# Causal linear attention followed by a top-p routed mixture of experts

A Trainium2 kernel in raw Bass, and a series of changes to it. Each change is traced through the code, then its result is given.

The kernel first handles 4096 tokens in eight blocks of 512: it normalises them, projects queries, keys and values, forms masked scores, and accumulates attention outputs in the PSUM banks `O[0]` and `O[1]`. Each engine runs its own program, split into `first_half` and, on every engine but the sync engine, `second_half` per block and interleaved across neighbouring blocks, and counting semaphores such as `s_ok`, `on_ok`, `qk_ok` and `y_ok` order every hand-over between engines. The tensor engine fills the banks `A`, `S` and `O`, the scalar and vector engines read them out, the GpSimd engine does elementwise work and issues indirect DMAs, and the sync engine issues the plain loads and stores. The blocks also compute top-p routing, so that a second phase can run each expert over tiles of 256 gathered tokens and add the weighted rows into `out`. Buffers made with `sb2` for that phase reuse the memory of the `sb1` buffers of the first.

## The inputs

The reference program's inputs, by name, type and shape:

~~~text
L0_attn_x: float32 [16, 256, 256]
L0_attn_wq: float32 [256, 256]
L0_attn_wk: float32 [256, 256]
L0_attn_wv: float32 [256, 256]
L0_attn_wo: float32 [256, 256]
L0_attn_fq1_w: float32 [16, 16]
L0_attn_fq1_b: float32 [16]
L0_attn_fq2_w: float32 [16, 16]
L0_attn_fq2_b: float32 [16]
L0_attn_fk1_w: float32 [16, 16]
L0_attn_fk1_b: float32 [16]
L0_attn_fk2_w: float32 [16, 16]
L0_attn_fk2_b: float32 [16]
L0_attn_norm_w: float32 [16]
L0_ffn_router_w: float32 [8, 256]
L0_ffn_gate_w: float32 [8, 512, 256]
L0_ffn_up_w: float32 [8, 512, 256]
L0_ffn_down_w: float32 [8, 256, 512]
~~~

## The kernel

This version passes the check below. Parts that the changes do not touch are left out, as marked.

~~~python
from contextlib import ExitStack
import concourse.bass as bass
from concourse import mybir
from concourse.alu_op_type import AluOpType as ALU
F32 = mybir.dt.float32
F32R = mybir.dt.float32r
BF16 = mybir.dt.bfloat16
I32 = mybir.dt.int32
U32 = mybir.dt.uint32
ACT = mybir.ActivationFunctionType
X_AXIS = mybir.AxisListType.X
P = 128
NT = 4096
D = 256
KC = D // P
BLK = 512
NBLK = NT // BLK
TT = BLK // P
DK = 16
HH = P // DK
PAIRS = HH // 2
NE = 8
NI = 512
IC = NI // P
TOP_P = 0.9
LN_EPS = 1e-5
RMS_EPS = 1e-5
AUG = D + NE
FT = 256
SUB = FT // P
MAX_TILES = NT // FT
WE = KC * NI * 2 + IC * D
PIECES = 4
PW = WE // PIECES
NGROUP = 2 * 2 * PAIRS
NS = 8
LAG = 2
DMA = 16
def pair(p):
    g = p % 2 * 2
    return p // 4, p // 2 % 2, (g, g + 1)
class Chain:
    def __init__(self, eng, sem, base=None):
        self.eng, self.sem, self.base, self.n = eng, sem, base, 0
    def link(self, ins):
        ins.then_inc(self.sem, 1)
        self.n += 1
        self.eng.wait_ge(self.sem, self.n if self.base is None else self.base + self.n)
class TileCounts:
# ... lines 50 to 55 left out
    def load_next(self, e):
        n = self.eng.value_load(self.n_tiles[0:1, bass.ds(e, 1)], min_val=1, max_val=MAX_TILES)
        self.eng.reg_mov(self.following, n)
    def now(self):
        return self.eng.snap(self.present, min_val=1, max_val=MAX_TILES)
    def step(self):
        self.eng.reg_mov(self.present, self.following)
def build(nc, x, wqk_nat, small, wvr, wo, wffn, out):
    ctx = ExitStack()
    with ctx:
        def sb(name, shape, dt=F32):
            return ctx.enter_context(nc.sbuf_tensor(name, shape, dt))
        def ps(name, shape, dt=F32):
            return ctx.enter_context(nc.psum_tensor(name, shape, dt))
        def sem(name):
            return ctx.enter_context(nc.semaphore(name))
        x_blk = x.rearrange("(s t p) d -> s p t d", t=TT, p=P)
        out_blk = out.rearrange("(s t p) d -> s p t d", t=TT, p=P)
        table = nc.dram_tensor("gather_table", [NT, AUG], F32, kind="Internal").ap()
# ... lines 75 to 91 left out
        wqk_lo = sb("wqk_lo", [P, 4, KC, D], F32R)
        wvr_hi = sb("wvr_hi", [P, KC, AUG], F32R)
        wvr_lo = sb("wvr_lo", [P, KC, AUG], F32R)
        wo_hi = sb("wo_hi", [P, KC, D], F32R)
        wo_lo = sb("wo_lo", [P, KC, D], F32R)
        feat = sb("feat", [P, 4, P])
        w_raw = sb("w_raw", [P, WE])
        w_hi = [sb("w_hi0", [P, WE], F32R)]
        w_lo = [sb("w_lo0", [P, WE], F32R)]
        base = sb("base", [P, TT + 1, NE])
        from_end = sb("from_end", [P, TT])
        tile_no = sb("tile_no", [P, TT])
        idx_acc = sb("idx_acc", [P, NE, 2, NT // P])
        idx_all = sb("idx_all", [P, NE * (NT // P)], U32)
        n_tiles = sb("n_tiles", [1, NE + 1], I32)
        ybuf = sb("ybuf", [P, SUB, D])
        s_idx = sb("s_idx", [P, SUB], U32)
        ph1 = ExitStack()
        def sb1(name, shape, dt=F32):
            return ph1.enter_context(nc.sbuf_tensor(name, shape, dt))
        xa = sb1("xa", [P, TT, D])
        stats = sb1("stats", [P, TT, 6])
        mv = sb1("mv", [P, TT, 2])
        rstd_x = sb1("rstd_x", [P, TT])
        var_eps = sb1("var_eps", [P, TT])
        newton = sb1("newton", [P, TT])
        ln_x = sb1("ln_x", [P, TT])
        ln_o = sb1("ln_o", [P, 2, BLK])
        slot_i = sb1("slot_i", [P, TT, NE], I32)
        lo_i = sb1("lo_i", [P, TT, NE], I32)
        xna = sb1("xna", [P, TT, AUG])
        xT_hi = sb1("xT_hi", [P, KC, BLK], F32R)
# ... lines 124 to 152 left out
        slot_lo = sb1("slot_lo", [P, TT, NE])
        slot_hi = sb1("slot_hi", [P, TT, NE])
        oh_lo = sb1("oh_lo", [P, TT * NE, P], BF16)
        oh_hi = sb1("oh_hi", [P, TT * NE, NT // P])
        oh_rhs = sb1("oh_rhs", [P, TT * NE, 2, NT // P], BF16)
        ph1.close()
        ph2 = ctx.enter_context(ExitStack())
        def sb2(name, shape, dt=F32):
            return ph2.enter_context(nc.sbuf_tensor(name, shape, dt))
        w_hi.append(sb2("w_hi1", [P, WE], F32R))
        w_lo.append(sb2("w_lo1", [P, WE], F32R))
        idx_f = sb2("idx_f", [P, NE, NT // P])
        cnt_i = sb2("cnt_i", [1, NE], I32)
        xg = sb2("xg", [P, SUB, AUG])
        g_idx = sb2("g_idx", [P, SUB], U32)
        gT_hi = sb2("gT_hi", [P, KC, FT], F32R)
        gT_lo = sb2("gT_lo", [P, KC, FT], F32R)
        sg = sb2("sg", [P, IC, FT])
        h = sb2("h", [P, IC, FT])
        h_hi = sb2("h_hi", [P, IC, FT], F32R)
        h_lo = sb2("h_lo", [P, IC, FT], F32R)
        w_tok = sb2("w_tok", [P, (NE * MAX_TILES + 1) * SUB * NE])
        A = [ps(f"A{i}", [P, 512]) for i in range(4)]
        S = [ps(f"S{i}", [P, 512]) for i in range(2)]
        k_banks = [(A[0], A[2]), (A[3], A[0])]
        q_banks = [(A[1], A[3]), (A[2], A[1])]
        values_banks = [A[0], A[1], A[2], A[3]]
        kt_banks = [A[0], A[3]]
        wo_banks = [A[2], A[1]]
        rank_bank = idx_bank = A[0]
        ms_bank = A[1]
        xt_banks = [A[2], A[0]]
        scores_banks = S
        O = [ps(f"O{i}", [P, 512]) for i in range(2)]
        names = ("small_in vo_in natural masks counts feat_ok fused_ps fused_ok split_ok setup_dve setup_act "
                 "x_in xn_ok xt_ps xhi_ok xlo_ok lg_ok proj_ps t2_ok qk_ok v_ps v_ok kf_ok kt_ps kt_ok kv_ps kv_ok "
                 "s_ps s_ok pv_ps sq_ok ms_ps ro_ok var_ok rs0_ok ln_x_ok ln_o_ok on_ok onhi_ok onlo_ok wo_ps xr_in yout_free y_ok "
                 "ls_ok ex_ok sel_ok rank_ps rank_ok slot_ok lo_ok oh_ok idx_ps idx_ok w_ok table_in "
                 "dve_step pool_step tab_ok w_in wsplit "
                 "gathered xg_free ghi_ok glo_ok gu_ps silu_ok h_free hhi_ok hlo_ok y_ps ya_ok yd_ok "
                 "wt_ok scattered pool_gate dve_gate pe_gate act_gate whi_ok")
        sems = {n: sem(n) for n in names.split()}
        (small_in, vo_in, natural, masks, counts, feat_ok, fused_ps, fused_ok, split_ok, setup_dve, setup_act,
         x_in, xn_ok, xt_ps, xhi_ok, xlo_ok, lg_ok, proj_ps, t2_ok, qk_ok, v_ps, v_ok, kf_ok, kt_ps, kt_ok, kv_ps, kv_ok,
         s_ps, s_ok, pv_ps, sq_ok, ms_ps, ro_ok, var_ok, rs0_ok, ln_x_ok, ln_o_ok, on_ok, onhi_ok, onlo_ok, wo_ps, xr_in, yout_free, y_ok,
         ls_ok, ex_ok, sel_ok, rank_ps, rank_ok, slot_ok, lo_ok, oh_ok, idx_ps, idx_ok, w_ok, table_in,
         dve_step, pool_step, tab_ok, w_in, wsplit,
         gathered, xg_free, ghi_ok, glo_ok, gu_ps, silu_ok, h_free, hhi_ok, hlo_ok, y_ps, ya_ok, yd_ok,
         wt_ok, scattered, pool_gate, dve_gate, pe_gate, act_gate, whi_ok) = [sems[n] for n in names.split()]
        nat = w_raw[:, 0:2 * KC * D].rearrange("p (m c k) -> p m c k", m=2, c=KC)
        wvr_raw = w_raw[:, 2 * KC * D:2 * KC * D + KC * AUG].rearrange("p (c k) -> p c k", c=KC)
        wo_raw = w_raw[:, 2 * KC * D + KC * AUG:3 * KC * D + KC * AUG].rearrange("p (c k) -> p c k", c=KC)
        down0 = 2 * KC * NI
        def bank_gu(ic):
            return (A[1], A[2], A[3], S[0])[ic]
        block = ctx.enter_context(nc.Block())
        @block.sync
        def _(sp):
            sp.dma_start(xa[:, :, :], x_blk[0]).then_inc(x_in, DMA)
            sp.dma_start(smalls[:, :], small).then_inc(small_in, DMA)
            sp.dma_start(nat, wqk_nat).then_inc(natural, DMA)
            sp.dma_start(wvr_raw, wvr).then_inc(vo_in, DMA)
            sp.dma_start(wo_raw, wo).then_inc(vo_in, DMA)
            sp.wait_ge(split_ok, 2)
            sp.dma_start(w_raw[:, :], wffn[0]).then_inc(w_in, DMA)
            sp.wait_ge(xn_ok, 1)
            sp.dma_start(xa[:, :, :], x_blk[1]).then_inc(x_in, DMA)
            def first_half(s, first, more):
                if not first:
                    sp.wait_ge(y_ok, 2 * s)
                    sp.dma_start(xr[:, :, :], x_blk[s - 1]).then_inc(xr_in, DMA)
                sp.wait_ge(w_ok, s + 1)
                sp.dma_start(table_blk[s], xna[:, :, :]).then_inc(table_in, DMA)
                if not first:
                    sp.wait_ge(y_ok, 2 * s + 2)
                    sp.dma_start(out_blk[s - 1], yout[:, :, :]).then_inc(yout_free, DMA)
                if more:
                    sp.wait_ge(xn_ok, s + 2)
                    sp.dma_start(xa[:, :, :], x_blk[s + 2]).then_inc(x_in, DMA)
            def next_weights(e):
                sp.wait_ge(wsplit, PIECES * e)
                sp.dma_start(w_raw[:, :], wffn[e]).then_inc(w_in, DMA)
            first_half(0, True, True)
            with sp.Fori(0, NBLK - 3) as s:
                first_half(s + 1, False, True)
            first_half(NBLK - 2, False, False)
            first_half(NBLK - 1, False, False)
            sp.wait_ge(y_ok, 2 * NBLK)
            sp.dma_start(xr[:, :, :], x_blk[NBLK - 1]).then_inc(xr_in, DMA)
            next_weights(1)
            sp.wait_ge(y_ok, 2 * NBLK + 2)
            sp.dma_start(out_blk[NBLK - 1], yout[:, :, :]).then_inc(yout_free, DMA)
            for e in range(2, NE):
                next_weights(e)
        @block.gpsimd
        def _(pool):
            g = nc.gpsimd
            g.memset(ident[:, :], 0.0).then_inc(pool_step, 1)
            g.memset(head_mask[:, :, :], 1.0).then_inc(pool_step, 1)
            g.memset(causal[:, :], 1.0).then_inc(pool_step, 1)
            g.memset(before[:, :], 1.0).then_inc(pool_step, 1)
            g.memset(lower_e[:, :, :], 1.0).then_inc(pool_step, 1)
            pool.wait_ge(pool_step, 5)
            g.affine_select(out=ident[:, :], in_=ident[:, :], compare_op=ALU.not_equal, fill=1.0,
                            base=0, pattern=[[-1, P]], channel_multiplier=1).then_inc(pool_step, 1)
            g.affine_select(out=head_mask[:, :, :], in_=head_mask[:, :, :], compare_op=ALU.is_ge, fill=0.0,
                            base=0, pattern=[[-DK, HH], [0, DK]], channel_multiplier=1).then_inc(pool_step, 1)
            g.affine_select(out=causal[:, :], in_=causal[:, :], compare_op=ALU.is_ge, fill=0.0,
# ... lines 261 to 285 left out
            def first_keys(s, half):
                pool.wait_ge(qk_ok, 6 * s + (2, 6)[half])
                first = [kz[:, half, par, :].rearrange("p (b c m) -> p b c m", b=2, c=2)[:, :, 0, :]
                         for par in range(2)]
                g.tensor_tensor(kf[:, half, :, :], first[0], first[1], ALU.add).then_inc(kf_ok, 1)
            def outputs_low(s, half):
                pool.wait_ge(onhi_ok, 2 * s + half + 1)
                g.tensor_tensor(on_lo[:, half, :], on[:, half, :], on_hi[:, half, :].bitcast(F32),
                                ALU.subtract).then_inc(onlo_ok, 1)
            def low_piece(par, c0):
                whi = w_hi[par][:, bass.ds(c0, PW)]
                g.tensor_tensor(w_lo[par][:, bass.ds(c0, PW)], w_raw[:, bass.ds(c0, PW)], whi.bitcast(F32),
                                ALU.subtract).then_inc(wsplit, 1)
            def add_rows():
                for sub in range(SUB):
                    pool.indirect_dma_start(
                        out=out, out_offset=bass.IndirectOffsetOnAxis(ap=s_idx[:, sub:sub + 1], axis=0),
                        in_=ybuf[:, sub, :], in_offset=None, compute_op=ALU.add).then_inc(scattered, DMA)
            def add_zeros(n):
                if n == 0:
                    pool.wait_ge(xn_ok, NBLK)
                    pool.wait_ge(yout_free, 2 * DMA)
                    g.iota(s_idx[:, :], pattern=[[P, SUB]], base=0, channel_multiplier=1).then_inc(pool_step, 1)
                    g.memset(ybuf[:, :, :], 0.0).then_inc(pool_step, 1)
                    pool.wait_ge(pool_step, 13)
                else:
                    pool.wait_ge(scattered, n * (SUB * DMA))
                add_rows()
            def first_half(s, first, last):
                if not first:
                    outputs_low(s - 1, 1)
                first_keys(s, 1)
                if last:
                    for piece in range(PIECES):
                        pool.wait_ge(whi_ok, piece + 1)
                        low_piece(0, piece * PW)
                    add_zeros(0)
            def second_half(s, last):
                if not last:
                    first_keys(s + 1, 0)
                outputs_low(s, 0)
# ... lines 327 to 339 left out
            def link(ins):
                ins.then_inc(pool_step, 1)
                pool.wait_ge(pool_step, pool.snap(step) + 1)
                pool.reg_add(step, step, 1)
                pool.sem_inc(pool_gate, 1)
            pool.wait_ge(tab_ok, 1)
            pool.wait_ge(table_in, DMA * NBLK)
            done = pool.alloc_register("tiles_done")
            col1 = pool.alloc_register("col1")
# ... lines 349 to 363 left out
            def scatter():
# ... lines 365 to 367 left out
                pool.wait_ge(yd_ok, n + 1)
                pool.wait_ge(scattered, (n + 1) * (SUB * DMA))
                pool.sem_inc(pool_gate, 1)
                link(g.tensor_copy(s_idx[:, :], idx_all[:, bass.ds(pool.snap(col2, min_val=0, max_val=NE * (NT // P) - SUB), SUB)]))
# ... lines 372 to 413 left out
            pool.reg_add(done, done, 1)
            pool.wait_ge(scattered, (pool.snap(done) + 1) * (SUB * DMA))
        @block.scalar
        def _(act):
            a = nc.scalar
            a.preload_act_table_set("natural_log_exp_and_others")
            def token_rstd(s):
                act.wait_ge(var_ok, s + 1)
                a.activation(ln_x[:, :], var_eps[:, :], ACT.Ln).then_inc(ln_x_ok, 1)
                act.wait_ge(ln_x_ok, s + 1)
                a.activation(rstd_x[:, :], ln_x[:, :], ACT.Exp, scale=-0.5).then_inc(rs0_ok, 1)
            def head_rstd(s, half):
                act.wait_ge(ms_ps, 2 * s + half + 1)
                a.activation(ln_o[:, half, :], ms_bank[:, :], ACT.Ln, bias=eps[:, 0:1]).then_inc(ln_o_ok, 1)
                act.wait_ge(ln_o_ok, 2 * s + half + 1)
                a.activation(rstd_o[:, half, :], ln_o[:, half, :], ACT.Exp, scale=-0.5).then_inc(ro_ok, 1)
            def heads_hi(s, half):
                act.wait_ge(on_ok, 2 * s + half + 1)
                a.activation(on_hi[:, half, :], on[:, half, :], ACT.Copy).then_inc(onhi_ok, 1)
            def front(s, banks=xt_banks):
                for c in range(KC):
                    act.wait_ge(xt_ps, KC * s + c + 1)
                    a.activation(xT_hi[:, c, :], banks[c][:, :], ACT.Copy).then_inc(xhi_ok, 1)
# ... lines 437 to 443 left out
            def keys2(s, half):
                act.wait_ge(proj_ps, 4 * s + (1, 4)[half])
                for par in range(2):
                    a.activation(t2k[:, half, par, :], k_banks[half][1][:, :], ACT.Identity, bias=parity_b[:, par:par + 1],
                                 scale=parity[:, par:par + 1]).then_inc(t2_ok, 1)
            def queries2(s, half):
                act.wait_ge(proj_ps, 4 * s + half + 2)
                a.activation(t2q[:, half, :], q_banks[half][1][:, :], ACT.Identity, bias=bq2[:, 0:1],
                             scale=DK ** -0.5).then_inc(t2_ok, 1)
            def high_piece(par, c0):
                a.activation(w_hi[par][:, bass.ds(c0, PW)], w_raw[:, bass.ds(c0, PW)], ACT.Copy).then_inc(whi_ok, 1)
            def values_out(s, t):
                act.wait_ge(v_ps, TT * s + (1, 3, 2, 4)[t])
                a.activation(vz[:, t, :, 0:4:3, :], values_banks[t][:, 0:D].rearrange("p (g e d) -> p g e d", e=2, d=DK),
                             ACT.Copy).then_inc(v_ok, 1)
            def keys_by_token(s, half):
                act.wait_ge(kt_ps, 2 * s + half + 1)
                a.activation(k_tok[:, half, :, :].rearrange("p b m -> p (b m)"), kt_banks[half][:, 0:2 * P],
                             ACT.Copy).then_inc(kt_ok, 1)
            def squares(s, half):
                act.wait_ge(pv_ps, 4 * s + 2 * (half + 1))
                a.activation(sq[:, half, :], O[half][:, :], ACT.Square).then_inc(sq_ok, 1)
            def first_half(s, first, last):
                if not first:
                    squares(s - 1, 1)
                values_out(s, 0)
                values_out(s, 2)
                if not first:
                    head_rstd(s - 1, 1)
                    heads_hi(s - 1, 1)
                values_out(s, 1)
                values_out(s, 3)
                keys_by_token(s, 0)
                act.wait_ge(ls_ok, s + 1)
                a.activation(ex[:, :, :], ls[:, :, :], ACT.Exp).then_inc(ex_ok, 1)
                if not last:
                    token_rstd(s + 1)
                if not first:
                    one_hot_tokens(s - 1)
                queries2(s, 1)
                keys2(s, 1)
                if last:
                    act.wait_ge(w_in, DMA)
                    for piece in range(PIECES):
                        high_piece(0, piece * PW)
                keys_by_token(s, 1)
                squares(s, 0)
            def second_half(s, last):
                if not last:
                    front(s + 1)
                head_rstd(s, 0)
                if not last:
                    keys2(s + 1, 0)
                    queries2(s + 1, 0)
                heads_hi(s, 0)
# ... lines 499 to 524 left out
            def tokens_hi(n):
                act.wait_ge(xg_free, n + 2)
                a.activation(gT_hi[:, :, :].rearrange("p c t -> p (c t)"), A[0][:, :], ACT.Copy).then_inc(ghi_ok, 1)
            tokens_hi(0)
            tiles = TileCounts(act, n_tiles)
            with act.Fori(0, NE // 2) as ep:
                for par in range(2):
# ... lines 532 to 538 left out
                    def next_weights():
                        act.wait_ge(yd_ok, act.snap(done) + 2)
                        act.wait_ge(w_in, (ep * 2 + (par + 2)) * DMA)
                        act.sem_inc(act_gate, 1)
                    with act.Fori(0, n) as j:
# ... lines 544 to 562 left out
                        tokens_hi(t + 1)
                        act.wait_ge(y_ps, t * SUB + 1)
                        act.wait_ge(scattered, (t + 3) * (SUB * DMA))
                        a.activation(ybuf[:, 0, :], O[0][:, 0:D], ACT.Copy,
                                     scale=w_tok[:, bass.ds(t * (SUB * NE) + (ep * 2 + par), 1)]).then_inc(ya_ok, 1)
                        act.reg_add(done, done, 1)
                    tiles.step()
        @block.vector
        def _(dve):
# ... lines 572 to 574 left out
            def norm_stats(s, chain):
                dve.wait_ge(x_in, DMA * s + DMA)
                for t in range(TT):
                    last = v.bn_stats(stats[:, t, :], xa[:, t, :])
                chain.link(last)
                dve.sem_inc(dve_gate, 1)
                for t in range(TT):
                    last = v.bn_aggr(mv[:, t, :], stats[:, t, :])
                chain.link(last)
                v.tensor_scalar(var_eps[:, :], mv[:, :, 1], LN_EPS, None, ALU.add).then_inc(var_ok, 1)
            def norm_refine(s, chain):
# ... lines 586 to 589 left out
                chain.link(v.tensor_tensor(rstd_x[:, :], rstd_x[:, :], newton[:, :], ALU.mult))
            def norm_apply(s, first=False):
                if not first:
                    dve.wait_ge(table_in, DMA * s)
                    dve.wait_ge(xt_ps, KC * s)
                for t in range(TT):
# ... lines 596 to 598 left out
            def tokens_low(s, c, banks=xt_banks):
                dve.wait_ge(xhi_ok, KC * s + c + 1)
                v.tensor_tensor(xT_lo[:, c, :], banks[c][:, :], xT_hi[:, c, :].bitcast(F32), ALU.subtract).then_inc(xlo_ok, 1)
            def logits_out(s, half):
                dve.wait_ge(v_ok, TT * s + 2 * half + 2)
                v.tensor_copy(lg[:, half, :], values_banks[half][:, D:AUG])
                v.tensor_copy(lg[:, half + 2, :], values_banks[half + 2][:, D:AUG]).then_inc(lg_ok, 1)
            def queries(s, half):
                dve.wait_ge(t2_ok, 6 * s + half + 3)
                v.scalar_tensor_tensor(q[:, half, :], q_banks[half][0][:, :], smalls[:, 4 * DK:4 * DK + 1], t2q[:, half, :],
                                       ALU.add, ALU.mult).then_inc(qk_ok, 1)
            def keys(s, half):
                for par in range(2):
                    dve.wait_ge(t2_ok, 6 * s + (1, 5)[half] + par)
                    v.scalar_tensor_tensor(kz[:, half, par, :], k_banks[half][0][:, :], smalls[:, 4 * DK + 2:4 * DK + 3],
                                           t2k[:, half, par, :], ALU.add, ALU.mult).then_inc(qk_ok, 1)
            def masked_scores(s, i):
                dve.wait_ge(s_ps, NGROUP * s + i + 1)
                v.tensor_tensor(s_sb[:, i % NS, :, :], scores_banks[i % 2][:, :].rearrange("p (n c) -> p n c", n=4),
                                causal[:, :].unsqueeze(1).to_broadcast([P, 4, P]), ALU.mult).then_inc(s_ok, 1)
            def softmax_head(s, chain):
                dve.wait_ge(lg_ok, 2 * s + 2)
                chain.link(v.tensor_reduce(mx[:, :], lg[:, :, :], axis=X_AXIS, op=ALU.max))
                v.tensor_tensor(ls[:, :, :], lg[:, :, :], mx[:, :].unsqueeze(2).to_broadcast([P, TT, NE]),
                                ALU.subtract).then_inc(ls_ok, 1)
            def softmax_tail(s, chain):
                dve.wait_ge(ex_ok, s + 1)
                chain.link(v.tensor_reduce(sm[:, :], ex[:, :, :], axis=X_AXIS, op=ALU.add))
                chain.link(v.reciprocal(sm[:, :], sm[:, :]))
                chain.link(v.tensor_tensor(pr[:, :, :], ex[:, :, :], sm[:, :].unsqueeze(2).to_broadcast([P, TT, NE]),
                                           ALU.mult))
            def choose(s, step, chain):
                pf = pr[:, :, :].unsqueeze(2).to_broadcast([P, TT, NE, NE])
                pe = pr[:, :, :].unsqueeze(3).to_broadcast([P, TT, NE, NE])
                if step == 0:
                    v.tensor_tensor(c_gt[:, :, :, :], pf, pe, ALU.is_gt)
                    chain.link(v.tensor_tensor(c_eq[:, :, :, :], pf, pe, ALU.is_equal))
                if step == 1:
                    chain.link(v.tensor_tensor(c_eq[:, :, :, :], c_eq[:, :, :, :],
                                               lower_e[:, :, :].unsqueeze(1).to_broadcast([P, TT, NE, NE]), ALU.mult))
                    chain.link(v.tensor_tensor(c_gt[:, :, :, :], c_gt[:, :, :, :], c_eq[:, :, :, :], ALU.add))
                if step == 2:
                    chain.link(v.tensor_tensor(c_gt[:, :, :, :], c_gt[:, :, :, :], pf, ALU.mult))
                    chain.link(v.tensor_reduce(cum[:, :, :], c_gt[:, :, :, :], axis=X_AXIS, op=ALU.add))
                    chain.link(v.tensor_scalar(keep[:, :, :], cum[:, :, :], TOP_P, None, ALU.is_le))
                    v.tensor_copy(sel[:, :, :], keep[:, :, :]).then_inc(sel_ok, 1)
                    v.tensor_tensor(xna[:, :, D:AUG], pr[:, :, :], keep[:, :, :], ALU.mult).then_inc(w_ok, 1)
            def slots(s, step, chain):
                if step == 0:
                    dve.wait_ge(rank_ps, s + 1)
                    for t in range(TT):
                        chain.link(v.tensor_tensor(base[:, t + 1, :], base[:, t, :],
                                                   rank_bank[:, TT * NE + t * NE:TT * NE + (t + 1) * NE], ALU.add))
                    v.tensor_tensor(slot[:, :, :], rank_bank[:, 0:TT * NE].rearrange("p (t e) -> p t e", t=TT),
                                    base[:, 0:TT, :], ALU.add).then_inc(rank_ok, 1)
                    return
                chain.link(v.tensor_scalar(keep[:, :, :], keep[:, :, :], -1.0, 1.0, ALU.mult, ALU.add))
                chain.link(v.tensor_tensor(keep[:, :, :], keep[:, :, :],
                                           from_end[:, :].unsqueeze(2).to_broadcast([P, TT, NE]), ALU.mult))
                dve.wait_ge(rank_ok, s + 1)
                chain.link(v.tensor_tensor(slot[:, :, :], slot[:, :, :], keep[:, :, :], ALU.add))
                chain.link(v.tensor_copy(slot_i[:, :, :], slot[:, :, :]))
                chain.link(v.tensor_scalar(lo_i[:, :, :], slot_i[:, :, :], P - 1, None, ALU.bitwise_and))
                chain.link(v.tensor_copy(slot_lo[:, :, :], lo_i[:, :, :]))
                chain.link(v.tensor_tensor(slot_hi[:, :, :], slot[:, :, :], slot_lo[:, :, :], ALU.subtract))
                n = TT * NE
                hi = slot_hi[:, :, :].rearrange("p t e -> p (t e)")
                v.tensor_tensor(oh_hi[:, :, :], hi_iota[:, :].unsqueeze(1).to_broadcast([P, n, NT // P]),
                                hi.unsqueeze(2).to_broadcast([P, n, NT // P]), ALU.is_equal).then_inc(slot_ok, 1)
                v.tensor_scalar(from_end[:, :], from_end[:, :], float(-BLK), None, ALU.add)
                chain.link(v.tensor_copy(base[:, 0, :], base[:, TT, :]))
            def one_hot(s, t):
                ins = v.tensor_tensor(oh_lo[:, t * NE:(t + 1) * NE, :], lo_iota[:, :].unsqueeze(1).to_broadcast([P, NE, P]),
                                      slot_lo[:, t, :].unsqueeze(2).to_broadcast([P, NE, P]), ALU.is_equal)
                if t == TT - 1:
                    ins.then_inc(lo_ok, 1)
            def head_norm(s, half, chain):
                dve.wait_ge(ro_ok, 2 * s + half + 1)
                v.tensor_tensor(on[:, half, :], O[half][:, :], rstd_o[:, half, :], ALU.mult).then_inc(on_ok, 1)
            def state(s, half):
                dve.wait_ge(kv_ps, 2 * s + half + 1)
                v.tensor_tensor(kv[:, half, :, :], kt_banks[half][:, 2 * P:4 * P].rearrange("p (n m) -> p n m", n=2),
                                head_mask[:, :, :].rearrange("p h d -> p (h d)").unsqueeze(1).to_broadcast([P, 2, P]),
                                ALU.mult).then_inc(kv_ok, 1)
            def add_residual(s, i):
                if i == 0:
                    dve.wait_ge(xr_in, DMA * s + DMA)
                    dve.wait_ge(yout_free, DMA * s + DMA)
                dve.wait_ge(wo_ps, 2 * s + i + 1)
                v.tensor_tensor(yout[:, 2 * i:2 * i + 2, :], wo_banks[i][:, :].rearrange("p (t d) -> p t d", t=2),
                                xr[:, 2 * i:2 * i + 2, :], ALU.add).then_inc(y_ok, 1)
            def add_indices(s):
                dve.wait_ge(idx_ps, s + 1)
                v.tensor_tensor(idx_acc[:, :, :, :].rearrange("p e a n -> p (e a n)"),
                                idx_bank[:, :], idx_acc[:, :, :, :].rearrange("p e a n -> p (e a n)"),
                                ALU.add).then_inc(idx_ok, 1)
                v.tensor_scalar(tile_no[:, :], tile_no[:, :], float(TT), None, ALU.add)
            def first_half(s, first, last, chain):
                logits_out(s, 0)
                masked_scores(s, 0)
                masked_scores(s, 1)
                if not first:
                    one_hot(s - 1, 2)
                    one_hot(s - 1, 3)
                    head_norm(s - 1, 1, chain)
                logits_out(s, 1)
                masked_scores(s, 2)
                masked_scores(s, 3)
                softmax_head(s, chain)
                if not last:
                    norm_stats(s + 1, chain)
                softmax_tail(s, chain)
                masked_scores(s, 4)
                masked_scores(s, 5)
                state(s, 0)
                queries(s, 1)
                if not last:
                    norm_refine(s + 1, chain)
                choose(s, 0, chain)
                masked_scores(s, 6)
                masked_scores(s, 7)
                keys(s, 1)
                choose(s, 1, chain)
                choose(s, 2, chain)
                masked_scores(s, 8)
                masked_scores(s, 9)
                if not first:
                    add_residual(s - 1, 0)
                    add_residual(s - 1, 1)
                slots(s, 0, chain)
                if not last:
                    norm_apply(s + 1)
                masked_scores(s, 10)
                masked_scores(s, 11)
                state(s, 1)
                if not first:
                    add_indices(s - 1)
            def second_half(s, last, chain):
                if not last:
                    slots(s, 1, chain)
                masked_scores(s, 12)
                masked_scores(s, 13)
                if not last:
                    for c in range(KC):
                        tokens_low(s + 1, c)
                    one_hot(s, 0)
                masked_scores(s, 14)
                masked_scores(s, 15)
                head_norm(s, 0, chain)
                if not last:
                    keys(s + 1, 0)
                if last:
                    slots(s, 1, chain)
                    one_hot(s, 0)
                    head_norm(s, 1, chain)
                one_hot(s, 1)
                if not last:
                    queries(s + 1, 0)
            chain = Chain(dve, dve_step, None)
# ... lines 758 to 808 left out
            dve.wait_ge(idx_ok, NBLK + 1)
            dve.wait_ge(table_in, DMA * NBLK)
            chain.link(v.scalar_tensor_tensor(idx_f[:, :, :], idx_acc[:, :, 1, :], float(P), idx_acc[:, :, 0, :],
                                              ALU.mult, ALU.add))
# ... lines 813 to 835 left out
            with dve.Fori(0, NE // 2) as ep:
                for par in range(2):
                    n = tiles.now()
                    tiles.load_next(ep * 2 + (par + 1))
                    with dve.Fori(0, n):
# ... lines 841 to 847 left out
                        tokens_lo(t + 1)
                        dve.wait_ge(y_ps, t * SUB + 2)
                        dve.wait_ge(scattered, (t + 3) * (SUB * DMA))
                        v.tensor_scalar(ybuf[:, 1, :], O[1][:, 0:D],
                                        w_tok[:, bass.ds(t * (SUB * NE) + (NE + par) + ep * 2, 1)], None,
                                        ALU.mult).then_inc(yd_ok, 1)
                        dve.reg_add(done, done, 1)
                    tiles.step()
        @block.tensor
        def _(pe):
            mm = nc.tensor.matmul
            def product(out_ap, l_hi, l_lo, r_hi, r_lo, n, k):
                mm(out_ap, l_hi, r_hi, start=(k == 0), stop=False)
                mm(out_ap, l_hi, r_lo, start=False, stop=False)
                return mm(out_ap, l_lo, r_hi, start=False, stop=(k == n - 1))
            def transposes(s, c, banks=xt_banks):
                pe.wait_ge(xn_ok, s + 1)
                for t in range(TT):
                    last = nc.tensor.transpose(banks[c][:, t * P:(t + 1) * P], xna[:, t, c * P:(c + 1) * P], ident[:, :])
                last.then_inc(xt_ps, 1)
            def project(bank, f, half):
                w = slice(half * P, (half + 1) * P)
                for c in range(KC):
                    last = product(bank[:, :], wqk_hi[:, f, c, w], wqk_lo[:, f, c, w], xT_hi[:, c, :], xT_lo[:, c, :], KC, c)
                return last
            def values_logits(s, t):
# ... lines 874 to 877 left out
                o.then_inc(v_ps, 1)
            def scores(s, p, first=False):
                half, chunk, gs = pair(p)
                if p == 4:
                    pe.wait_ge(qk_ok, 6 * s + 6)
                if p or not first:
                    pe.wait_ge(s_ok, NGROUP * s + 2 * p)
                for n in range(4):
                    t, par = n // 2 * 2 + chunk, n % 2
                    tok = slice(t * P, (t + 1) * P)
                    for b, g in enumerate(gs):
                        rows = slice(32 * g, 32 * g + 32)
                        last = mm(scores_banks[b][:, n * P:(n + 1) * P], kz[rows, half, par, tok], q[rows, half, tok],
                                  start=True, stop=True, tile_position=(32 * g, 0))
                        if n == 3:
                            last.then_inc(s_ps, 1)
            def values(s, k, first=False):
                half, chunk = k // 2, k % 2
                if k == 0 and not first:
                    pe.wait_ge(on_ok, 2 * s - 1)
                if k == 0:
                    pe.wait_ge(v_ok, TT * s + 2)
                if k == 1:
                    pe.wait_ge(v_ok, TT * s + TT)
                if chunk == 1:
                    pe.wait_ge(kv_ok, 2 * s + half + 1)
                    for b in range(2):
                        second = slice((2 * b + 1) * P, (2 * b + 2) * P)
                        mm(O[half][:, second], kv[:, half, b, :], q[:, half, second], start=False, stop=True,
                           skip_group_check=True)
                pe.wait_ge(s_ok, NGROUP * s + PAIRS * (k + 1))
                for n in range(4):
                    t, par = n // 2 * 2 + chunk, n % 2
                    for g in range(PAIRS):
                        w = vz[:, t, half * PAIRS + g, 2 * par:2 * par + 2, :].rearrange("p a d -> p (a d)")
                        last = mm(O[half][32 * g:32 * g + 32, t * P:(t + 1) * P], w, s_sb[:, (PAIRS * k + g) % NS, n, :],
                                  start=(chunk == 0 and n == 0), stop=True, skip_group_check=True, tile_position=(0, 32 * g))
                last.then_inc(pv_ps, 1)
            def mean_squares(s, half):
                pe.wait_ge(sq_ok, 2 * s + half + 1)
                mm(ms_bank[:, :], head_mean[:, :], sq[:, half, :], start=True, stop=True).then_inc(ms_ps, 1)
            def slot_tokens(s):
                pe.wait_ge(oh_ok, s + 1)
                pe.wait_ge(lo_ok, s + 1)
                for e in range(NE):
                    for t in range(TT):
                        n = t * NE + e
                        o = mm(idx_bank[:, e * 64:(e + 1) * 64], oh_lo[:, n, :],
                               oh_rhs[:, n, :, :].rearrange("p a n -> p (a n)"), start=(t == 0), stop=(t == TT - 1))
                o.then_inc(idx_ps, 1)
# ... lines 928 to 935 left out
            def keys_by_token(s, half):
                pe.wait_ge(kf_ok, 2 * s + half + 1)
                for b in range(2):
                    o = nc.tensor.transpose(kt_banks[half][:, b * P:(b + 1) * P], kf[:, half, b, :], ident[:, :])
                o.then_inc(kt_ps, 1)
# ... lines 941 to 951 left out
            def first_half(s, first):
                pe.wait_ge(qk_ok, 6 * s + 2)
                if first:
                    pe.wait_ge(split_ok, 2)
                values_logits(s, 0)
                values_logits(s, 2)
                pe.wait_ge(qk_ok, 6 * s + 3)
                scores(s, 0, first)
                if not first:
                    mean_squares(s - 1, 1)
                    pe.wait_ge(ln_o_ok, 2 * s)
                values_logits(s, 1)
                values_logits(s, 3)
                pe.wait_ge(lg_ok, 2 * s + 1)
                keys_by_token(s, 0)
                scores(s, 1)
                project(q_banks[1][0], 0, 1)
                pe.wait_ge(lg_ok, 2 * s + 2)
                project(q_banks[1][1], 1, 1).then_inc(proj_ps, 1)
                state(s, 0)
                scores(s, 2)
                values(s, 0, first)
                project(k_banks[1][0], 2, 1)
                pe.wait_ge(kv_ok, 2 * s + 1)
                project(k_banks[1][1], 3, 1).then_inc(proj_ps, 1)
                scores(s, 3)
                if not first:
                    pe.wait_ge(qk_ok, 6 * s + 4)
                    output_projection(s - 1, 0)
                    output_projection(s - 1, 1)
                scores(s, 4)
                values(s, 1)
                keys_by_token(s, 1)
                ranks(s)
                scores(s, 5)
                state(s, 1)
                pe.wait_ge(rank_ok, s + 1)
                if not first:
                    slot_tokens(s - 1)
                    pe.wait_ge(on_ok, 2 * s)
            def second_half(s, last):
                if not last:
                    pe.wait_ge(y_ok, 2 * s + 1)
                    transposes(s + 1, 0)
                scores(s, 6)
                values(s, 2)
                if not last:
                    pe.wait_ge(idx_ok, s + 1)
                    transposes(s + 1, 1)
                pe.wait_ge(y_ok, 2 * s + 2)
                mean_squares(s, 0)
                scores(s, 7)
                if not last:
                    pe.wait_ge(xlo_ok, KC * s + 2 * KC)
                    project(k_banks[0][0], 2, 0)
                    project(k_banks[0][1], 3, 0).then_inc(proj_ps, 1)
                    pe.wait_ge(ln_o_ok, 2 * s + 1)
                    project(q_banks[0][0], 0, 0)
                    pe.wait_ge(kv_ok, 2 * s + 2)
                    project(q_banks[0][1], 1, 0).then_inc(proj_ps, 1)
                values(s, 3)
            pe.wait_ge(natural, DMA)
            for f in range(4):
# ... lines 1015 to 1031 left out
            with pe.Fori(0, NBLK - 2) as s:
                second_half(s, False)
                first_half(s + 1, False)
            second_half(NBLK - 2, False)
            first_half(NBLK - 1, False)
            second_half(NBLK - 1, True)
            pe.wait_ge(ln_o_ok, 2 * NBLK - 1)
            mean_squares(NBLK - 1, 1)
# ... lines 1040 to 1048 left out
            def tokens(n):
                pe.wait_ge(gathered, n * (SUB * DMA) + SUB * DMA)
                for c in range(KC):
                    for sub in range(SUB):
# ... lines 1053 to 1089 left out
def kernel(**inputs):
# ... lines 1091 to 1095 left out
    heads = lambda v: np.tile(v, (HH, 1))
# ... lines 1097 to 1109 left out
    args = {n: nc.dram_tensor(n, v.shape, mybir.dt.from_np(v.dtype), kind="ExternalInput").ap()
            for n, v in arrays.items()}
    out = nc.dram_tensor("out", [NT, D], F32, kind="ExternalOutput").ap()
# ... lines 1113 to 1116 left out
~~~

## The check

Each version is built for the chip and then run in the instruction-level simulator with its race detector on. The run must end, and the outputs must be finite and agree with the reference within bounds. A version can fail by a data race (a PSUM bank conflict among them), a semaphore race, a deadlock, NaN or inf, wrong values, a read of memory that it has not written, or a refusal by the build. The simulator fills memory that was never written with NaN and refuses most reads of bytes that still belong to an earlier tile.

## Change 1, to the kernel above

~~~diff
--- before.py
+++ after.py
@@ -988,13 +988,12 @@
                 pe.wait_ge(rank_ok, s + 1)
                 if not first:
                     slot_tokens(s - 1)
-                    pe.wait_ge(on_ok, 2 * s)
-            def second_half(s, last):
+            def second_half(s, last, first=False):
                 if not last:
                     pe.wait_ge(y_ok, 2 * s + 1)
                     transposes(s + 1, 0)
                 scores(s, 6)
-                values(s, 2)
+                values(s, 2, first)
                 if not last:
                     pe.wait_ge(idx_ok, s + 1)
                     transposes(s + 1, 1)
~~~

The change removes the `on_ok` wait that ended the tensor engine's `first_half`, and gives `second_half` a `first` parameter that it passes to `values(s, 2, first)`. Two things are to be checked: whether the remaining waits order the `O[1]` writes of `values(s, 2)` after `head_norm(s - 1, 1)` has read that bank, and whether that order also holds in the last block, where `second_half` skips its first `y_ok` wait.

In `values(s, 2)`, `k` is 2, so `if k == 0 and not first:` adds no wait, whatever `first` is. The call still runs `pe.wait_ge(s_ok, NGROUP * s + PAIRS * (k + 1))`, which asks for 16s + 12. The twelfth increment of block s comes from `masked_scores(s, 11)`. In the vector engine's `first_half`, `head_norm(s - 1, 1)` stands after `masked_scores(s, 1)` and before `masked_scores(s, 2)`. The Trainium skill's page "PSUM — Partial Sum Buffer" states that the VectorE queue is strict FIFO, so the read of `O[1]` is over when that count is reached. The scalar engine's read in `squares(s - 1, 1)` is covered too: `mean_squares(s - 1, 1)` made the tensor engine wait for `sq_ok` at 2s.

In block 7, `if not last:` skips the first `y_ok` wait and the transposes. The `s_ok` wait stands under no such condition and asks for 16 * 7 + 12 = 124. `head_norm(6, 1)` and `masked_scores(7, 11)` both belong to the vector engine's `first_half` of block 7, in that order, so the same wait covers the last block.

Verdict: it passes the check.

Result: the version passed the check.

## Change 2, to the kernel above

~~~diff
--- before.py
+++ after.py
@@ -231,7 +231,7 @@
                     sp.dma_start(xa[:, :, :], x_blk[s + 2]).then_inc(x_in, DMA)
             def next_weights(e):
                 sp.wait_ge(wsplit, PIECES * e)
-                sp.dma_start(w_raw[:, :], wffn[e]).then_inc(w_in, DMA)
+                sp.dma_start(w_raw[:, :], wffn[min(e, NE - 1)]).then_inc(w_in, DMA)
             first_half(0, True, True)
             with sp.Fori(0, NBLK - 3) as s:
                 first_half(s + 1, False, True)
@@ -242,7 +242,7 @@
             next_weights(1)
             sp.wait_ge(y_ok, 2 * NBLK + 2)
             sp.dma_start(out_blk[NBLK - 1], yout[:, :, :]).then_inc(yout_free, DMA)
-            for e in range(2, NE):
+            for e in range(2, NE + 1):
                 next_weights(e)
         @block.gpsimd
         def _(pool):
~~~

The change makes the sync engine call `next_weights` once more, for `e = NE`, loading `wffn[NE - 1]` into `w_raw` again and raising `w_in` once more. Two things are to be checked: whether `wsplit` reaches `PIECES * NE` so that the added wait ends, and whether no engine still needs the earlier contents of `w_raw` when the added load overwrites them.

`low_piece` raises `wsplit` once per piece, and four pieces cover one expert's `w_raw`. `next_weights(7)` waits for 28, the pieces of experts 0 to 6, and the added call waits for `PIECES * NE` = 32, the pieces of all eight. Expert 7 is split from the load that brings `w_in` to 128, so the count does not depend on the added load.

After the setup, `w_raw` is read by `high_piece` and `low_piece`. At `wsplit` 32 the last `low_piece` is done, and it read the matching `w_hi` too, so no contents are still needed.

What remains is who waits for the added DMA. The kernel above makes eight loads, so `w_in` ends at 8 * 16 = 128, and that kernel ends. The scalar engine's `act.wait_ge(w_in, (ep * 2 + (par + 2)) * DMA)` would ask for 144 only at `ep` 3, `par` 1, which could never have been satisfied there, so no executed wait exceeds 128. The ninth load raises `w_in` to 144 with no engine ordered after it: the program can end while those increments are still outstanding. The values in `out` do not depend on them.

Verdict: it fails with a semaphore race.

Result: the version failed with a semaphore race.

~~~text
SemaphoreRace: The program ends on core 0 but no engine of the core is ordered after these semaphore increments. Wait for each on core 0 before the program ends (a plain Pool drain also waits for Pool's own DMAs):
  semaphore $159 w_in: SP (I-133) (incremented it to 144)
~~~

## Change 3, to the kernel above

~~~diff
--- before.py
+++ after.py
@@ -627,7 +627,7 @@
                 chain.link(v.reciprocal(sm[:, :], sm[:, :]))
                 chain.link(v.tensor_tensor(pr[:, :, :], ex[:, :, :], sm[:, :].unsqueeze(2).to_broadcast([P, TT, NE]),
                                            ALU.mult))
-            def choose(s, step, chain):
+            def choose(s, step, chain, first=False):
                 pf = pr[:, :, :].unsqueeze(2).to_broadcast([P, TT, NE, NE])
                 pe = pr[:, :, :].unsqueeze(3).to_broadcast([P, TT, NE, NE])
                 if step == 0:
@@ -642,6 +642,8 @@
                     chain.link(v.tensor_reduce(cum[:, :, :], c_gt[:, :, :, :], axis=X_AXIS, op=ALU.add))
                     chain.link(v.tensor_scalar(keep[:, :, :], cum[:, :, :], TOP_P, None, ALU.is_le))
                     v.tensor_copy(sel[:, :, :], keep[:, :, :]).then_inc(sel_ok, 1)
+                    if not first:
+                        dve.wait_ge(table_in, DMA * s)
                     v.tensor_tensor(xna[:, :, D:AUG], pr[:, :, :], keep[:, :, :], ALU.mult).then_inc(w_ok, 1)
             def slots(s, step, chain):
                 if step == 0:
@@ -696,14 +698,12 @@
             def first_half(s, first, last, chain):
                 logits_out(s, 0)
                 masked_scores(s, 0)
-                masked_scores(s, 1)
                 if not first:
                     one_hot(s - 1, 2)
                     one_hot(s - 1, 3)
                     head_norm(s - 1, 1, chain)
                 logits_out(s, 1)
-                masked_scores(s, 2)
-                masked_scores(s, 3)
+                masked_scores(s, 1)
                 softmax_head(s, chain)
                 if not last:
                     norm_stats(s + 1, chain)
~~~

The change adds a `table_in` wait to `choose` before the `xna` weight columns are written, moves `masked_scores(s, 1)` after `logits_out(s, 1)`, and removes the calls `masked_scores(s, 2)` and `masked_scores(s, 3)`. Two things are to be checked: whether the `table_in` count awaited in `choose` is always reached, and whether `s_ok` and `s_sb` receive every group that `scores` and `values` depend on.

`choose` is called without `first`, so every block waits for `table_in` at `DMA * s`. The sync engine stores `table_blk[s - 1]` after `w_ok` at s, which `choose(s - 1, 2, chain)` posts one block earlier. `norm_apply(s)` already waited for that same count, and in block 0 it is 0, so this wait ends.

Each `masked_scores` raises `s_ok` by one. In block 0 the vector engine now runs groups 0 and 1 and then, after `softmax_tail`, group 4. On the tensor engine `scores(0, 0, first)` raises `s_ps` to 2. `scores(0, 1)` waits for `s_ok` 2, gets it, and raises `s_ps` to 4. `scores(0, 2)` waits for `s_ok` at 2 * 2 = 4, but only two groups have been processed.

`masked_scores(0, 4)` waits for `s_ps` at 5, which only `scores(0, 2)` can bring. The vector engine waits for the tensor engine at 4 of 5, and the tensor engine waits for the vector engine at 2 of 4. Slots 2 and 3 of `s_sb` are also left unfilled, but `values(0, 0)` stands behind `scores(0, 2)`, so the circle is met first.

Verdict: it deadlocks.

Result: the version deadlocked.

~~~text
DeadlockException: Deadlock detected!
simulate(): machine quiescent with 52 timeline(s) still parked — deadlock:
  core 0 I-1427: parked on SemWait { wait: SyncWait { sync_type: semaphore, id: 127, ant_name: Some("s_ps"), wait_mode: sem_ge_imm, wait_value: Some(5), wait_reg: None }, receive_overhead_ns: 7 }
  core 0 I-1429: parked on DeviceAcquire { device: Engine { engine: DVE, component: WAIT_STAGE }, role: OTHER, parts: DeviceParts { mask: 65535, mode: 0 } }
  core 0 I-1431: parked on DeviceAcquire { device: Engine { engine: DVE, component: WAIT_STAGE }, role: OTHER, parts: DeviceParts { mask: 65535, mode: 0 } }
  core 0 I-1433: parked on DeviceAcquire { device: Engine { engine: DVE, component: WAIT_STAGE }, role: OTHER, parts: DeviceParts { mask: 65535, mode: 0 } }
[cut]
~~~
